# A change to a kernel

A Trainium2 kernel in Tile for eight cores. Each change is traced through the code before it is run; then its result is given, and at the end why.

## The inputs

From the reference program:

~~~python
kernel_name = 'mk_prb_d1_jaxref_r8_18aa20'
~~~

The reference program's inputs, by name, type and shape, before any split over the cores:

~~~text
L0_attn_x: bfloat16 [2, 1024, 256]
L0_attn_wq_down: bfloat16 [256, 192]
L0_attn_wq_nope: bfloat16 [192, 2048]
L0_attn_wq_rope: bfloat16 [192, 1024]
L0_attn_wkv_down: bfloat16 [256, 64]
L0_attn_wv_up: bfloat16 [64, 3072]
L0_attn_wk_nope: bfloat16 [64, 2048]
L0_attn_wk_rope: bfloat16 [64, 1024]
L0_attn_wo: bfloat16 [3072, 256]
L0_ffn_gate_w: bfloat16 [32, 256]
L0_ffn_w_gate_proj: bfloat16 [32, 96, 256]
L0_ffn_w_up_proj: bfloat16 [32, 96, 256]
L0_ffn_w_down_proj: bfloat16 [32, 256, 96]
~~~

## The kernel

This version passes the check below.

~~~python
import numpy as np
import ml_dtypes
import concourse.bass as bass
import concourse.tile as tile
from concourse import mybir
from concourse.kernels.custom_comms.mesh import tile_mesh_allgather_device, tile_mesh_alltoall_device
BF = mybir.dt.bfloat16
F32 = mybir.dt.float32
ACT = mybir.ActivationFunctionType
ALU = mybir.AluOpType
AX = mybir.AxisListType
ET = mybir.EngineType
G4 = ("core_b", "hbm")
CORES = [list(range(8))]
def input_shard_spec():
    return {
        "L0_attn_x": ("core_a", None, None),
        "L0_attn_wq_nope": (None, G4),
        "L0_attn_wq_rope": (None, G4),
        "L0_attn_wv_up": (None, G4),
        "L0_attn_wk_nope": (None, G4),
        "L0_attn_wk_rope": (None, G4),
        "L0_attn_wo": (G4, None),
        "L0_ffn_w_gate_proj": (G4, None, None),
        "L0_ffn_w_up_proj": (G4, None, None),
        "L0_ffn_w_down_proj": (G4, None, None),
    }
def _tables():
    inv = 1.0 / 10000.0 ** (np.arange(0, 64, 2, dtype=np.float32) / np.float32(64))
    fr = np.outer(np.arange(1024, dtype=np.float32), inv).astype(np.float32)
    c = np.cos(fr).T
    s = np.sin(fr).T
    cos = np.concatenate([c, c, c, c], 0)
    sin = np.concatenate([-s, s, -s, s], 0)
    return cos.astype(ml_dtypes.bfloat16), sin.astype(ml_dtypes.bfloat16)
def _consts():
    k = np.zeros((128, 160), np.float32)
    k[:, 0:128] = np.eye(128)
    for r in range(8):
        for p in range(16):
            k[r * 16 + p, 128 + (r // 4) * 16 + p] = 1.0
    return k.astype(ml_dtypes.bfloat16)
def kernel(tc, ins, outs):
    nc = tc.nc
    out = outs[0]
    x = ins["L0_attn_x"]
    SCALE = 1.0 / 192.0**0.5
    RLO, RHI = 1e-30, 1e25
    cos_np, sin_np = _tables()
    cos_d = nc.inline_tensor(cos_np, name="ropecos")
    sin_d = nc.inline_tensor(sin_np, name="ropesin")
    k_d = nc.inline_tensor(_consts(), name="kconsts")
    with (
        tc.tile_pool(name="cst", bufs=1) as cp,
        tc.tile_pool(name="wrk", bufs=3) as wp,
        tc.tile_pool(name="pss", bufs=2, space=bass.MemoryType.PSUM) as psS,
        tc.tile_pool(name="psa", bufs=2, space=bass.MemoryType.PSUM) as psA,
        tc.tile_pool(name="psb", bufs=2, space=bass.MemoryType.PSUM) as psB,
        nc.allow_non_contiguous_dma(reason="weight layouts"),
    ):
        def big():
            return psS.tile([128, 1024], F32, name="s")
        def pa(dt=F32):
            return psA.tile([128, 512 if dt == F32 else 1024], dt, name="a")
        def pb(dt=F32):
            return psB.tile([128, 512 if dt == F32 else 1024], dt, name="b")
        xs = cp.tile([128, 8, 256], BF, name="xs")
        xv = x[0].rearrange("(j p) c -> p j c", p=128)
        nc.sync.dma_start(out=xs[:, 0:4, :], in_=xv[:, 0:4, :])
        nc.sync.dma_start(out=xs[:, 4:8, :], in_=xv[:, 4:8, :])
        kc = cp.tile([128, 160], BF, name="kc")
        nc.scalar.dma_start(out=kc[:], in_=k_d[:, :])
        ident = kc[:, 0:128]
        sel = kc[:, 128:160]
        wqd = cp.tile([128, 2, 192], BF, name="wqd")
        nc.scalar.dma_start(out=wqd[:], in_=ins["L0_attn_wq_down"].rearrange("(h c) r -> c h r", c=128))
        wkn = cp.tile([64, 512], BF, name="wkn")
        nc.sync.dma_start(out=wkn[:], in_=ins["L0_attn_wk_nope"][:, :])
        wqn = cp.tile([96, 2, 512], BF, name="wqn")
        nc.scalar.dma_start(out=wqn[:], in_=ins["L0_attn_wq_nope"].rearrange("(h r) n -> r h n", r=96))
        gw = cp.tile([32, 256], BF, name="gw")
        nc.scalar.dma_start(out=gw[:], in_=ins["L0_ffn_gate_w"][:, :])
        wg = cp.tile([128, 6, 256], BF, name="wg")
        wu = cp.tile([128, 6, 256], BF, name="wu")
        nc.sync.dma_start(out=wg[:], in_=ins["L0_ffn_w_gate_proj"].rearrange("e i c -> (e i) c").rearrange("(p k) c -> p k c", k=6))
        wqr = cp.tile([96, 2, 256], BF, name="wqr")
        nc.sync.dma_start(out=wqr[:], in_=ins["L0_attn_wq_rope"].rearrange("(h r) n -> r h n", r=96))
        wkvd = cp.tile([128, 2, 2, 64], BF, name="wkvd")
        nc.sync.dma_start(out=wkvd[:, :, 0, :], in_=ins["L0_attn_wkv_down"].rearrange("(h c) r -> c h r", c=128))
        wkr = cp.tile([128, 256], BF, name="wkr")
        for lo in (0, 64):
            nc.gpsimd.dma_start(out=wkr[lo:lo + 64, :], in_=ins["L0_attn_wk_rope"][:, :])
        nc.sync.dma_start(out=wu[:], in_=ins["L0_ffn_w_up_proj"].rearrange("e i c -> (e i) c").rearrange("(p k) c -> p k c", k=6))
        cosT = cp.tile([128, 1024], BF, name="cosT")
        sinT = cp.tile([128, 1024], BF, name="sinT")
        nc.sync.dma_start(out=cosT[:], in_=cos_d[:, :])
        nc.sync.dma_start(out=sinT[:], in_=sin_d[:, :])
        wd = cp.tile([128, 2, 8, 96], BF, name="wd")
        for hh in range(2):
            nc.sync.dma_start(out=wd[:, hh, :, :], in_=ins["L0_ffn_w_down_proj"][:, hh * 128:(hh + 1) * 128, :].rearrange("e c i -> c e i"))
        wvu = cp.tile([64, 768], BF, name="wvu")
        nc.gpsimd.dma_start(out=wvu[:], in_=ins["L0_attn_wv_up"][:, :])
        wo = cp.tile([96, 8, 256], BF, name="wo")
        nc.sync.dma_start(out=wo[:], in_=ins["L0_attn_wo"].rearrange("(n d) c -> d n c", d=96))
        mhalf = cp.tile([128, 8], F32, name="mhalf")
        nc.gpsimd.memset(mhalf[:], -0.5)
        va = cp.tile([128, 8, 65], BF, name="va")
        nc.gpsimd.memset(va[:, :, 64:65], 1.0)
        pid = nc.vector.partition_id()
        loc0 = nc.vector.snap((pid % 4) * 8)
        st = cp.tile([128, 8, 6], F32, name="st")
        mv = cp.tile([128, 8, 2], F32, name="mv")
        rstd = cp.tile([128, 8], F32, name="rstd")
        nbias = cp.tile([128, 8], F32, name="nbias")
        xn = cp.tile([128, 8, 256], BF, name="xn")
        xnT = cp.tile([128, 2, 1024], BF, name="xnT")
        wqdT = cp.tile([96, 2, 256], BF, name="wqdT")
        gwT = cp.tile([128, 2, 32], BF, name="gwT")
        wknT = cp.tile([128, 4, 64], BF, name="wknT")
        chT = cp.tile([128, 4, 256], BF, name="chT")
        bq = cp.tile([128, 2, 2, 2, 64], BF, name="bq")
        wqrP = cp.tile([128, 2, 256], BF, name="wqrP")
        wkrP = cp.tile([128, 4, 2, 32], BF, name="wkrP")
        wgT = cp.tile([128, 2, 6, 2, 128], BF, name="wgT")
        wgTf = wgT[:].rearrange("p a b k e -> p (a b k) e")
        wdT = cp.tile([128, 6, 256], BF, name="wdT")
        wvT = cp.tile([96, 2, 4, 64], BF, name="wvT")
        wvo = cp.tile([128, 2, 256], BF, name="wvo")
        latT = cp.tile([128, 1024], BF, name="latT")
        KT = cp.tile([128, 4, 1024], BF, name="KT")
        QT = cp.tile([128, 4, 1024], BF, name="QT")
        hT = cp.tile([128, 6, 1024], BF, name="hT")
        wexp = cp.tile([128, 1024], BF, name="wexp")
        vcopy = lambda o, i: nc.vector.tensor_copy(out=o, in_=i)
        acopy = lambda o, i: nc.scalar.copy(o, i)
        with tc.manual_schedule(engines={ET.PE, ET.Activation, ET.Pool, ET.DVE}):
            def bn(j):
                nc.vector.bn_stats(out=st[:, j, :], in_=xs[:, j, :])
            def ag(j):
                nc.vector.bn_aggr(out=mv[:, j, :], in_=st[:, j, :])
            def rs_(hf):
                sl = slice(4 * hf, 4 * hf + 4)
                nc.vector.tensor_scalar(rstd[:, sl], mv[:, sl, 1], 1e-5, None, ALU.add)
                nc.gpsimd.tensor_tensor(out=rstd[:, sl], in0=rstd[:, sl], in1=mhalf[:, sl], op=ALU.pow)
            def xn_(hf):
                for j in range(4 * hf, 4 * hf + 4):
                    nc.vector.tensor_scalar(xn[:, j, :], xs[:, j, :], mv[:, j, 0:1], rstd[:, j:j + 1], ALU.subtract, ALU.mult)
            def xtrans(hf, ev):
                pt = pa(BF)
                for ch in range(2):
                    for jj in range(4):
                        nc.tensor.transpose(pt[:, ch * 512 + jj * 128: ch * 512 + (jj + 1) * 128], xn[:, 4 * hf + jj, ch * 128:(ch + 1) * 128], ident)
                ev(xnT[:, :, hf * 512:(hf + 1) * 512], pt[:].rearrange("p (a b) -> p a b", a=2))
            blocks = [(w, ch, k) for w in range(2) for k in range(6) for ch in range(2)]
            def wtrans(n0, ev):
                pt = pb(BF)
                for n in range(8):
                    w, ch, k = blocks[n0 + n]
                    nc.tensor.transpose(pt[:, n * 128:(n + 1) * 128], (wg, wu)[w][:, k, ch * 128:(ch + 1) * 128], ident)
                ev(wgTf[:, n0:n0 + 8, :], pt[:].rearrange("p (a b) -> p a b", a=8))
            def wdtrans(k0, nk, ev):
                pt = pb(BF)
                for k in range(nk):
                    for hh in range(2):
                        nc.tensor.transpose(pt[:, k * 256 + hh * 128:k * 256 + (hh + 1) * 128], wd[:, hh, :, :].rearrange("p e (i k) -> p (e i) k", k=6)[:, :, k0 + k], ident)
                ev(wdT[:, k0:k0 + nk, :], pt[:, 0:nk * 256].rearrange("p (a b) -> p a b", a=nk))
            junk = cp.tile([128, 512], BF, name="junk")
            nc.vector.memset(junk[:], 0.0)
            pj = big()
            for i in range(9):
                nc.tensor.matmul(pj[:, 0:512], junk[:, 0:128], junk[:], start=True, stop=True)
            bn(0)
            for j in range(1, 8):
                bn(j)
                ag(j - 1)
                if j == 4:
                    rs_(0)
            ag(7)
            rs_(1)
            xn_(0)
            xn_(1)
            nc.gpsimd.tensor_copy(out=wkvd[:, :, 1, :], in_=wkvd[:, :, 0, :])
            for j in range(2):
                wv_ = wkr[:].rearrange("p (h f j) -> p h f j", h=4, j=2)[:, :, :, j]
                nc.gpsimd.tensor_copy(out=wkrP[:, :, j, :], in_=wv_)
            ptw = pb(BF)
            for ch in range(2):
                for q in range(2):
                    nc.tensor.transpose(ptw[0:96, (q * 2 + ch) * 128:(q * 2 + ch + 1) * 128], wqd[:, ch, q * 96:(q + 1) * 96], ident)
            acopy(wqdT[:].rearrange("p a b -> p (a b)"), ptw[0:96, 0:512])
            ptn = pa(BF)
            for h in range(4):
                nc.tensor.transpose(ptn[:, h * 64: (h + 1) * 64], wkn[:, h * 128:(h + 1) * 128], ident[0:64, 0:64])
            acopy(wknT[:].rearrange("p a b -> p (a b)"), ptn[:, 0:256])
            for i in range(4):
                nc.tensor.matmul(pj[:, 0:512], junk[:, 0:128], junk[:], start=True, stop=True)
            pc = big()
            for h in range(4):
                for q in range(2):
                    nc.tensor.matmul(pc[:, h * 256:(h + 1) * 256], wqn[:, q, h * 128:(h + 1) * 128], wqdT[:, q, :], start=q == 0, stop=q == 1)
            acopy(chT[:], pc[:].rearrange("p (a b) -> p a b", a=4))
            w0 = []
            wtrans(0, lambda o, i: w0.append((o, i)))
            ptg = psS.tile([128, 2048], BF, name="s")
            for ch in range(2):
                nc.tensor.transpose(ptg[:, ch * 32: ch * 32 + 32], gw[:, ch * 128:(ch + 1) * 128], ident[0:32, 0:32])
            vcopy(gwT[:].rearrange("p a b -> p (a b)"), ptg[:, 0:64])
            xtrans(0, acopy)
            pr = pb()
            for ch in range(2):
                for q in range(2):
                    nc.tensor.matmul(pr[:, ch * 256:(ch + 1) * 256], wqdT[:, q, ch * 128:(ch + 1) * 128], wqr[:, q, :], start=q == 0, stop=q == 1)
            xtrans(1, vcopy)
            for j in range(2):
                acopy(wqrP[:].rearrange("p a (h j f) -> p (a h) j f", h=4, j=2)[:, :, j, :],
                      pr[:].rearrange("p (ah f j) -> p ah f j", ah=8, j=2)[:, :, :, j])
            acopy(*w0[0])
        with tc.manual_schedule(engines={ET.SP}):
            pb_ = pa()
            for h in range(4):
                for ch in range(2):
                    o = ch * 256 + (h // 2) * 128 + (1 - h % 2) * 64
                    nc.tensor.matmul(pb_[:, o:o + 64], chT[:, h, ch * 128:(ch + 1) * 128], wknT[:, h, :], start=True, stop=True)
            def unit(u):
                J, k = 1 - u // 6, u % 6
                js = slice(J * 512, (J + 1) * 512)
                pg = pa()
                pu = pb()
                for ch in range(2):
                    nc.tensor.matmul(pg[:], wgT[:, 0, k, ch, :], xnT[:, ch, js], start=ch == 0, stop=ch == 1)
                for ch in range(2):
                    nc.tensor.matmul(pu[:], wgT[:, 1, k, ch, :], xnT[:, ch, js], start=ch == 0, stop=ch == 1)
                th = wp.tile([128, 512], F32, name="th", bufs=3)
                sg = wp.tile([128, 512], BF, name="sg", bufs=3)
                uw = wp.tile([128, 512], BF, name="uw", bufs=8)
                nc.scalar.activation(th[:], pg[:], ACT.Tanh, scale=0.5)
                nc.vector.scalar_tensor_tensor(out=sg[:], in0=th[:], scalar=1.0, in1=pg[:], op0=ALU.add, op1=ALU.mult)
                nc.vector.tensor_tensor(out=uw[:], in0=pu[:], in1=sg[:], op=ALU.mult)
                (nc.vector if u > 9 or u < 1 or u % 2 else nc.gpsimd).tensor_tensor(out=hT[:, k, js], in0=uw[:], in1=wexp[:, js], op=ALU.mult)
            ropes = {}
            def rope_start(which, pair, t2eng=None):
                pp = big()
                for J in range(2):
                    o = pp[:, J * 512:(J + 1) * 512]
                    if which == "k":
                        nc.tensor.matmul(o, wkrP[J * 64:J * 64 + 64, 2 * pair:2 * pair + 2, :, :].rearrange("p a b c -> p (a b c)"), latT[J * 64:J * 64 + 64, J * 512:(J + 1) * 512], start=True, stop=True)
                    else:
                        for ch in range(2):
                            nc.tensor.matmul(o, wqrP[:, ch, pair * 128:(pair + 1) * 128], xnT[:, ch, J * 512:(J + 1) * 512], start=ch == 0, stop=ch == 1)
                raw = wp.tile([128, 1024], BF, name="raw")
                acopy(raw[:], pp[:])
                sw = wp.tile([128, 1024], BF, name="sw")
                for a in range(4):
                    b = a ^ 1
                    (nc.gpsimd if a > 1 and which == "q" and pair == 0 else nc.sync).dma_start(out=sw[b * 32:(b + 1) * 32, :], in_=raw[a * 32:(a + 1) * 32, :])
                t2 = wp.tile([128, 1024], BF, name="t2")
                ropes[which, pair] = (raw, sw, t2)
            def rope_t2(which, pair, eng):
                raw, sw, t2 = ropes[which, pair]
                eng.tensor_tensor(out=t2[:], in0=sw[:], in1=sinT[:], op=ALU.mult)
            def rope_mul(which, pair, eng=None):
                raw, sw, t2 = ropes[which, pair]
                t1 = wp.tile([128, 1024], BF, name="t1", bufs=4)
                (eng or nc.gpsimd).tensor_tensor(out=t1[:], in0=raw[:], in1=cosT[:], op=ALU.mult)
                ropes[which, pair] = (t1, sw, t2)
            def rope_end(which, pair):
                dst = KT if which == "k" else QT
                t1, sw, t2 = ropes[which, pair]
                for q in range(2):
                    s = slice(q * 64, (q + 1) * 64)
                    nc.vector.tensor_tensor(out=dst[s, 2 * pair + q, :], in0=t1[s, :], in1=t2[s, :], op=ALU.add)
            def qabs(pair):
                pp = big()
                for J in range(2):
                    for ch in range(2):
                        nc.tensor.matmul(pp[:, J * 512:(J + 1) * 512], bq[:, ch, pair, :, :].rearrange("p a b -> p (a b)"), xnT[:, ch, J * 512:(J + 1) * 512], start=ch == 0, stop=ch == 1)
                acopy(QT[64:128, 2 * pair, :], pp[64:128, :])
                (vcopy if pair else acopy)(QT[0:64, 2 * pair + 1, :], pp[0:64, :])
            rope_start("q", 0)
            pk = big()
            pl = pa()
            for J in range(2):
                for ch in range(2):
                    nc.tensor.matmul(pk[:, J * 512:(J + 1) * 512], wkvd[:, ch, :, :].rearrange("p a b -> p (a b)"), xnT[:, ch, J * 512:(J + 1) * 512], start=ch == 0, stop=ch == 1)
            for j in range(8):
                for ch in range(2):
                    nc.tensor.matmul(pl[:, j * 32:(j + 1) * 32], xnT[:, ch, j * 128:(j + 1) * 128], gwT[:, ch, :], start=ch == 0, stop=ch == 1)
            lg = cp.tile([128, 8, 32], F32, name="lg")
            vcopy(lg[:].rearrange("p a b -> p (a b)"), pl[:, 0:256])
            acopy(latT[:], pk[:])
            acopy(bq[:].rearrange("p a b c d -> p (a b c d)"), pb_[:])
            rope_start("k", 0)
            for lo in (0, 64):
                hh = KT[lo:lo + 64, :, :].rearrange("p (a b) t -> p a b t", b=2)[:, :, 1 - lo // 64, :]
                nc.gpsimd.dma_start(out=hh, in_=latT[lo:lo + 64, :].unsqueeze(1).broadcast_to([64, 2, 1024]))
            top = cp.tile([128, 8, 8], F32, name="top")
            for j in range(8):
                nc.vector.max(out=top[:, j, :], in_=lg[:, j, :])
            lgl = cp.tile([128, 8, 8], F32, name="lgl")
            vcopy(lgl[:], lg[:, :, bass.ds(loc0, 8)])
            dt_ = cp.tile([128, 8, 16], F32, name="dt_")
            mx = top[:, :, 0:1].broadcast_to([128, 8, 8])
            nc.vector.tensor_tensor(out=dt_[:, :, 0:8], in0=top[:], in1=mx, op=ALU.subtract)
            nc.vector.tensor_tensor(out=dt_[:, :, 8:16], in0=lgl[:], in1=mx, op=ALU.subtract)
            ex = cp.tile([128, 8, 16], F32, name="ex")
            nc.scalar.activation(ex[:], dt_[:], ACT.Exp)
            rope_mul("q", 0)
            rope_mul("k", 0)
            qabs(0)
            msk = cp.tile([128, 8, 8], F32, name="msk")
            nc.vector.tensor_tensor(out=msk[:], in0=lgl[:], in1=top[:, :, 7:8].broadcast_to([128, 8, 8]), op=ALU.is_ge)
            sm = cp.tile([128, 8], F32, name="sm")
            nc.vector.tensor_reduce(out=sm[:], in_=ex[:, :, 0:8], axis=AX.X, op=ALU.add)
            nc.vector.tensor_tensor(out=msk[:], in0=msk[:], in1=ex[:, :, 8:16], op=ALU.mult)
            nc.vector.reciprocal(out=sm[:], in_=sm[:])
            nc.vector.scalar_tensor_tensor(out=msk[:], in0=msk[:], scalar=0.5, in1=sm[:].unsqueeze(2).broadcast_to([128, 8, 8]), op0=ALU.mult, op1=ALU.mult)
            wrep = cp.tile([128, 64, 16], BF, name="wrep")
            vcopy(wrep[:], msk[:].rearrange("p a b -> p (a b)").unsqueeze(2).broadcast_to([128, 64, 16]))
            wtrans(8, acopy)
            wtrans(16, acopy)
            rope_t2("q", 0, nc.vector)
            rope_end("q", 0)
            rope_t2("k", 0, nc.vector)
            rope_end("k", 0)
            pv = pa(BF)
            for i in range(8):
                nc.tensor.transpose(pv[:, i * 64:(i + 1) * 64], latT[0:64, i * 128:(i + 1) * 128], ident[0:64, 0:64])
            acopy(va[:, :, 0:64], pv[:, 0:512].rearrange("p (a b) -> p a b", a=8))
            pt = pa(BF)
            for j in range(8):
                nc.tensor.transpose(pt[:, j * 128:(j + 1) * 128], wrep[:, j * 8:(j + 1) * 8, :].rearrange("p a b -> p (a b)"), ident)
            vcopy(wexp[:], pt[:])
            groups = {
                "B": [[(0, 0), (1, 256), (2, 512), (3, 768)]],
                "J": [[(0, 0), (1, 512)], [(2, 0), (3, 512)], [(4, 0), (5, 512), (7, 896)], [(6, 0)]],
            }
            T0 = {"A": 0, "B": 256, "J": 512}
            TN = {"A": 2, "B": 2, "J": 4}
            loc = {}
            pcs = {}
            ctxn = {}
            cT = {}
            po = {}
            part = {}
            rsall = cp.tile([128, 32], F32, name="rsall")
            rscol = {"J": 0, "B": 16, "A": 24}
            def mask(P, off):
                nc.gpsimd.affine_select(out=P[:, off:off + 128], in_=P[:, off:off + 128], pattern=[[1, 128]], compare_op=ALU.is_ge, fill=0.0, base=0, channel_multiplier=-1)
            def smm(ps, blk, h, i, off):
                t0 = max(T0[blk], 128 * i)
                w = T0[blk] + 128 * TN[blk] - t0
                nc.tensor.matmul(ps[:, off:off + w], KT[:, h, i * 128:(i + 1) * 128], QT[:, h, t0:t0 + w], start=True, stop=True)
                return t0, off + w
            def scores(blk, h, g):
                ps = big()
                P = wp.tile([128, 1024], BF, name="P", bufs=12)
                tot = 0
                for i, off in groups[blk][g]:
                    t0, e = smm(ps, blk, h, i, off)
                    loc[blk, h, i] = (P, off, t0)
                    tot = max(tot, e)
                nc.scalar.activation(P[:, 0:tot], ps[:, 0:tot], ACT.Exp, scale=SCALE)
                for i, off in groups[blk][g]:
                    if 128 * i >= T0[blk]:
                        mask(P, off)
            def scoresA(pair):
                ps = big()
                P = wp.tile([128, 1024], BF, name="P", bufs=12)
                for q in range(2):
                    for i, off in ((0, q * 512), (1, q * 512 + 256)):
                        t0, e = smm(ps, "A", 2 * pair + q, i, off)
                        loc["A", 2 * pair + q, i] = (P, off, t0)
                nc.scalar.activation(P[:].rearrange("p (q s) -> p q s", q=2)[:, :, 0:384], ps[:].rearrange("p (q s) -> p q s", q=2)[:, :, 0:384], ACT.Exp, scale=SCALE)
                for q in range(2):
                    mask(P, q * 512)
                    mask(P, q * 512 + 256)
            def pvmm(blk, h, jjs):
                if (blk, h) not in pcs:
                    pcs[blk, h] = pa()
                pc = pcs[blk, h]
                for jj in jjs:
                    j = T0[blk] // 128 + jj
                    for i in range(j + 1):
                        P, off, t0 = loc[blk, h, i]
                        o = off + 128 * j - t0
                        nc.tensor.matmul(pc[:, jj * 65:jj * 65 + 65], P[:, o:o + 128], va[:, i, :], start=i == 0, stop=i == j)
            def norm(blk, h):
                n = TN[blk]
                if blk not in ctxn:
                    ctxn[blk] = cp.tile([128, n, 256], BF, name="ctxn" + blk)
                    cT[blk] = cp.tile([128, 2, n * 128], BF, name="cT" + blk)
                pcv = pcs[blk, h][:, 0:n * 65].rearrange("p (a b) -> p a b", a=n)
                c0 = rscol[blk] + h * n
                rs = rsall[:, c0:c0 + n]
                nc.vector.reciprocal(out=rs, in_=pcv[:, :, 64])
                nc.vector.tensor_tensor(out=ctxn[blk][:, :, h * 64:(h + 1) * 64], in0=pcv[:, :, 0:64], in1=rs.unsqueeze(2).broadcast_to([128, n, 64]), op=ALU.mult)
            def ctxT(blk, pair):
                n = TN[blk]
                pt = pa(BF)
                for jj in range(n):
                    nc.tensor.transpose(pt[:, jj * 128:(jj + 1) * 128], ctxn[blk][:, jj, pair * 128:(pair + 1) * 128], ident)
                vcopy(cT[blk][:, pair, :], pt[:, 0:n * 128])
            def tailA():
                pc = big()
                pcv = pc[:].rearrange("p (h j b) -> p h j b", h=4, j=2)
                rs = rsall[:, 24:32].rearrange("p (h j) -> p h j", h=4)
                ctxn["A"] = cp.tile([128, 2, 256], BF, name="ctxnA")
                cT["A"] = cp.tile([128, 2, 256], BF, name="cTA")
                cv = ctxn["A"][:].rearrange("p j (h c) -> p h j c", h=4)
                for hp in range(2):
                    for h in (2 * hp, 2 * hp + 1):
                        for j in range(2):
                            for i in range(j + 1):
                                P, off, t0 = loc["A", h, i]
                                o = off + 128 * j - t0
                                nc.tensor.matmul(pcv[:, h, j, 0:65], P[:, o:o + 128], va[:, i, :], start=i == 0, stop=i == j)
                    sl = slice(2 * hp, 2 * hp + 2)
                    nc.vector.reciprocal(out=rs[:, sl, :], in_=pcv[:, sl, :, 64])
                    nc.vector.tensor_tensor(out=cv[:, sl, :, :], in0=pcv[:, sl, :, 0:64], in1=rs[:, sl, :].unsqueeze(3).broadcast_to([128, 2, 2, 64]), op=ALU.mult)
                pt = pa(BF)
                for hp in range(2):
                    for jj in range(2):
                        nc.tensor.transpose(pt[:, hp * 256 + jj * 128:hp * 256 + (jj + 1) * 128], ctxn["A"][:, jj, hp * 128:(hp + 1) * 128], ident)
                    vcopy(cT["A"][:, hp, :], pt[:, hp * 256:(hp + 1) * 256])
            def down(blk, jj):
                po[blk, jj] = pb()
                t = T0[blk] // 128 + jj
                for k in range(6):
                    nc.tensor.matmul(po[blk, jj][:, 0:256], hT[:, k, t * 128:(t + 1) * 128], wdT[:, k, :], start=k == 0, stop=False)
            def proj(blk, jj):
                for pair in range(2):
                    nc.tensor.matmul(po[blk, jj][:, 0:256], cT[blk][:, pair, jj * 128:(jj + 1) * 128], wvo[:, pair, :], start=False, stop=pair == 1)
            XB = {"J0": ("J", 0, 2), "J1": ("J", 2, 2), "B": ("B", 0, 2), "A0": ("A", 0, 1), "A1": ("A", 1, 1)}
            XE = {"B": 4}
            def check_sums():
                okr = cp.tile([128, 32], F32, name="okr")
                okn = cp.tile([128, 1], F32, name="okn")
                part["B"] = cp.tile([128, 516], BF, name="partB")
                nc.vector.tensor_scalar(okr[:], rsall[:], RLO, None, ALU.is_ge)
                nc.vector.scalar_tensor_tensor(out=okr[:], in0=rsall[:], scalar=RHI, in1=okr[:], op0=ALU.is_le, op1=ALU.mult)
                nc.vector.tensor_reduce(out=okn[:], in_=okr[:], axis=AX.X, op=ALU.add)
                nc.vector.tensor_scalar(part["B"][:, 512:516], okn[:].broadcast_to([128, 4]), -1.0, 32.0, ALU.mult, ALU.add)
            def evac(x, q):
                blk, j0, n = XB[x]
                if x not in part:
                    part[x] = cp.tile([128, n * 256 + XE.get(x, 0)], BF, name="part" + x)
                nc.vector.scalar_tensor_tensor(out=part[x][:, q * 256:(q + 1) * 256], in0=xs[:, T0[blk] // 128 + j0 + q, :], scalar=0.25, in1=po[blk, j0 + q][:, 0:256], op0=ALU.mult, op1=ALU.add)
            def finish(x, qs=None):
                blk, j0, n = XB[x]
                for q in qs or range(n):
                    down(blk, j0 + q)
                    proj(blk, j0 + q)
                    evac(x, q)
            got = {}
            red = {}
            every = {}
            def send(x):
                w = XB[x][2] * 256 + XE.get(x, 0)
                if x not in got:
                    got[x] = cp.tile([128, w], BF, name="got" + x)
                tile_mesh_alltoall_device(tc, got[x][:], part[x][:], "R (S p) f -> S (R p) f", replica_groups=CORES, stream=x)
            def reduce(x):
                blk, j0, n = XB[x]
                t0 = T0[blk] + 128 * j0
                h = n * 128
                w = n * 256 + XE.get(x, 0)
                if x not in red:
                    red[x] = cp.tile([32, w], BF, name="red" + x)
                    every[x] = cp.tile([128, 2, w], BF, name="every" + x)
                for q in range(2):
                    e = w if q else h
                    ps = pa() if blk == "A" else big()
                    nc.tensor.matmul(ps[0:32, 0:e - q * h], sel, got[x][:, q * h:e], start=True, stop=True)
                    (vcopy if q and (blk in "AB" or x == "J1") else acopy)(red[x][:, q * h:e], ps[0:32, 0:e - q * h])
                tile_mesh_allgather_device(tc, every[x][:], red[x][:], "R (b p) f -> S (R p) b f", {"b": 2}, replica_groups=CORES, stream=x + "g")
            def store(x, eng=None, bs=(0, 1)):
                blk, j0, n = XB[x]
                t0 = T0[blk] + 128 * j0
                eng = eng or nc.sync
                if n == 1:
                    eng.dma_start(out=out[:, t0:t0 + 128, :].rearrange("b p c -> p b c"), in_=every[x][:, :, 0:256])
                else:
                    for b in bs:
                        (nc.gpsimd if b and x == "B" else eng).dma_start(out=out[b, t0:t0 + 256, :].rearrange("(j p) c -> p j c", p=128), in_=every[x][:, b, 0:512].rearrange("p (j c) -> p j c", j=2))
            def exact_attention():
                Qf = QT[:].rearrange("p h t -> p (h t)")
                Kf = KT[:].rearrange("p h t -> p (h t)")
                with tc.For_i(0, 4, 1) as h:
                    for j in range(8):
                        blk = "A" if j < 2 else "B" if j < 4 else "J"
                        jj = j - T0[blk] // 128
                        w = 128 * (j + 1)
                        ps = big()
                        for s0 in range(0, w, 512):
                            e = min(w, s0 + 512)
                            nc.tensor.matmul(ps[:, s0:e], Qf[:, bass.ds(h * 1024 + j * 128, 128)], Kf[:, bass.ds(h * 1024 + s0, e - s0)], start=True, stop=True)
                        sc = wp.tile([128, 1024], F32, name="sc", bufs=2)
                        vcopy(sc[:, 0:w], ps[:, 0:w])
                        nc.gpsimd.affine_select(out=sc[:, j * 128:w], in_=sc[:, j * 128:w], pattern=[[-1, 128]], compare_op=ALU.is_ge, fill=-3.4e38, base=0, channel_multiplier=1)
                        mx_ = wp.tile([128, 1], F32, name="mx_")
                        nc.vector.tensor_reduce(out=mx_[:], in_=sc[:, 0:w], axis=AX.X, op=ALU.max)
                        nc.vector.tensor_scalar(sc[:, 0:w], sc[:, 0:w], mx_[:], None, ALU.subtract)
                        P = wp.tile([128, 1024], BF, name="P", bufs=12)
                        nc.scalar.activation(P[:, 0:w], sc[:, 0:w], ACT.Exp, scale=SCALE)
                        pt = pa(BF)
                        for i in range(j + 1):
                            nc.tensor.transpose(pt[:, i * 128:(i + 1) * 128], P[:, i * 128:(i + 1) * 128], ident)
                        PT = wp.tile([128, 1024], BF, name="P", bufs=12)
                        vcopy(PT[:, 0:w], pt[:, 0:w])
                        pc = pa()
                        for i in range(j + 1):
                            nc.tensor.matmul(pc[:, 0:65], PT[:, i * 128:(i + 1) * 128], va[:, i, :], start=i == 0, stop=i == j)
                        ri = wp.tile([128, 1], F32, name="ri")
                        nc.vector.reciprocal(out=ri[:], in_=pc[:, 64:65])
                        nc.vector.tensor_scalar(ctxn[blk][:, jj, bass.ds(h * 64, 64)], pc[:, 0:64], ri[:], None, ALU.mult)
                for blk in ("J", "B", "A"):
                    ctxT(blk, 0)
                    ctxT(blk, 1)
                for x in XB:
                    finish(x)
                    send(x)
                    reduce(x)
                    store(x, nc.gpsimd if XB[x][2] == 2 else nc.sync)
            def wvprep1():
                pt = pb(BF)
                for h in range(4):
                    for q in range(2):
                        nc.tensor.transpose(pt[0:96, (q * 4 + h) * 64:(q * 4 + h + 1) * 64], wvu[:, h * 192 + q * 96:h * 192 + (q + 1) * 96], ident[0:64, 0:64])
                vcopy(wvT[:].rearrange("p q h l -> p (q h l)"), pt[0:96, 0:512])
            def wvprep2():
                pw = pa()
                for h in range(4):
                    for q in range(2):
                        nc.tensor.matmul(pw[(h % 2) * 64:(h % 2) * 64 + 64, (h // 2) * 256:(h // 2 + 1) * 256], wvT[:, q, h, :], wo[:, 2 * h + q, :], start=q == 0, stop=q == 1)
                acopy(wvo[:].rearrange("p a b -> p (a b)"), pw[:])
            wvprep1()
            wdtrans(0, 4, acopy)
            rope_start("q", 1)
            rope_t2("q", 1, nc.gpsimd)
            rope_start("k", 1)
            rope_t2("k", 1, nc.gpsimd)
            fill = {
                (0, 2): [lambda: rope_mul("q", 1)],
                (0, 3): [lambda: rope_mul("k", 1)],
                (1, 0): [lambda: qabs(1), lambda: wdtrans(4, 2, acopy)],
                (2, 1): [wvprep2],
            }
            fu = {(0, 0): 0, (0, 1): 1, (0, 2): 2, (0, 3): 3, (1, 0): 4, (1, 2): 5, (1, 3): 6, (2, 0): 7, (2, 2): 8, (2, 3): 9, (3, 0): 10, (3, 2): 11}
            fill.setdefault((1, 0), []).extend([lambda: rope_end("q", 1)])
            fill.setdefault((1, 1), []).extend([lambda: rope_end("k", 1)])
            for h in range(4):
                for g in range(4):
                    scores("J", h, g)
                    if h > 0 and g == 1:
                        pvmm("J", h - 1, [0, 1])
                    if h > 0 and g == 2:
                        pvmm("J", h - 1, [2, 3])
                        norm("J", h - 1)
                    for f in fill.get((h, g), []):
                        f()
                    if (h, g) in fu:
                        unit(fu[h, g])
                if h == 2:
                    ctxT("J", 0)
            scoresA(0)
            pvmm("J", 3, [0, 1])
            scoresA(1)
            pvmm("J", 3, [2, 3])
            norm("J", 3)
            scores("B", 0, 0)
            scores("B", 1, 0)
            tailA()
            scores("B", 2, 0)
            ctxT("J", 1)
            scores("B", 3, 0)
            for h in range(4):
                pvmm("B", h, [0, 1])
                norm("B", h)
            finish("J0")
            send("J0")
            finish("J1")
            send("J1")
        with tc.manual_schedule(engines={ET.PE, ET.Activation, ET.DVE}):
            reduce("J0")
            store("J0", bs=(0,))
            ctxT("B", 0)
            ctxT("B", 1)
            check_sums()
            finish("B", [0])
            reduce("J1")
            store("J1", bs=(0,))
            store("J0", bs=(1,))
            store("J1", bs=(1,))
            finish("B", [1])
            send("B")
            finish("A0")
            send("A0")
            finish("A1")
            send("A1")
            reduce("B")
            reduce("A0")
            reduce("A1")
            store("B")
            store("A0")
            store("A1", nc.scalar)
        ones = cp.tile([128, 1], BF, name="ones")
        nc.gpsimd.memset(ones[:], 1.0)
        pf = pb()
        nc.tensor.matmul(pf[0:1, 0:2], ones[:], every["B"][:, :, 512], start=True, stop=True)
        bad = cp.tile([1, 1], mybir.dt.int32, name="bad")
        badf = cp.tile([1, 1], F32, name="badf")
        nc.vector.tensor_reduce(out=badf[:], in_=pf[0:1, 0:2], axis=AX.X, op=ALU.add)
        vcopy(bad[:], badf[:])
        nbad = nc.values_load(bad[:], skip_runtime_bounds_check_because="only compared with zero, never used as an address")
        with tc.If(nbad > 0):
            exact_attention()
~~~

## The check

Each version is built for the chip and then run in the instruction-level simulator with its race detector on. The run must end, and the outputs must be finite and agree with the reference within bounds. A version can fail by a data race, a semaphore race, a deadlock, NaN or inf, wrong values, a read of memory that it has not written, or a refusal by the build. The simulator fills memory that was never written with NaN and refuses most reads of bytes that still belong to an earlier tile. Tile gives a tile its slot at its first write; tiles of one tag take their slots in the order in which the code first writes them, while other ready work may be reordered; a deadlock over slots is found when the kernel is built.

## Change 1, to the kernel above

~~~diff
--- before.py
+++ after.py
@@ -586,8 +586,10 @@
             ctxT("B", 0)
             ctxT("B", 1)
             check_sums()
-            finish("B", [0])
+            down("B", 0)
+            proj("B", 0)
             reduce("J1")
+            evac("B", 0)
             store("J1", bs=(0,))
             store("J0", bs=(1,))
             store("J1", bs=(1,))
~~~

### Trace

1. The diff has one hunk in the last `manual_schedule` block.
   - `finish("B", [0])` is replaced by `down("B", 0)` and `proj("B", 0)`. They touch `po["B", 0]` (pool psB, tag "b"), `hT`, `wdT`, `cT["B"]` and `wvo`.
   - `evac("B", 0)` is added after `reduce("J1")`. It touches `part["B"]` columns 0:256, `xs[:, 2, :]` and `po["B", 0][:, 0:256]`.

2. Is any call lost or doubled? `finish` runs `for q in qs or range(n)`. The list `[0]` is truthy, so the old call ran q = 0 with j0 = 0: `down("B", 0)`, `proj("B", 0)`, `evac("B", 0)`. All three appear exactly once in the new text with the same arguments. `finish("B", [1])` is untouched. Only the place of `evac` differs.

3. PE order. Before, PE ran down (6 matmuls), proj (2 matmuls), then the two `sel` matmuls of `reduce("J1")`. The moved `evac` is a `nc.vector` instruction, so the PE sequence is identical. The group on `po["B", 0]` starts at k = 0 (`start=k == 0`) and ends at pair 1 (`stop=pair == 1`), so it is closed before the `sel` matmuls begin. Their flags act on another bank: `ps = pa() if blk == "A" else big()` with blk "J" gives tag "s". The Trainium skill's PSUM page says a starting matmul clears bits in its own bank only, so the finished sum stays whole.

4. PSUM slots. Does holding `po["B", 0]` longer starve tag "b"? psB has 2 slots of one bank. `reduce("J1")` draws two `big()` tiles and no `pb()`. The earlier "b" tiles `po["J", 2]` and `po["J", 3]` come from `finish("J1")`, whose evacs are in the previous block. The next `pb()` is in `down("B", 1)`, written after `evac("B", 0)`; even without that it has the other slot. For `down("A", 0)` the slot of `po["B", 0]` is needed, and its reader `evac("B", 0)` stands well before it in DVE order. This closes.

5. Tag "s" slots. `reduce("J0")` uses two tiles, read by `acopy` at q = 0 and `acopy` at q = 1 (x is "J0"). `reduce("J1")` takes the next two: q = 0 columns 0:256 read by `acopy`, q = 1 columns 256:512 read by `vcopy`, since `x == "J1"`. None of these readers waits on `evac("B", 0)`.

6. DVE order, the one real alteration. New order: the `vcopy`s of `ctxT("B", 0)` and `ctxT("B", 1)`, `check_sums`, the `vcopy` into `red["J1"][:, 256:512]`, then `evac("B", 0)`. Can it cycle? The `vcopy` waits for the `sel` matmul, which waits for `got["J1"]`, filled by `send("J1")`. That send reads `part["J1"]`, written by `finish("J1")` in the previous block. No link leads to `part["B"]` or `po["B", 0]`. On the PE side the `sel` matmul follows `proj("B", 0)`, which needs `cT["B"]` from `vcopy`s that precede it on DVE. No cycle forms. All eight cores run this text, so a peer's J1 data likewise never waits on its B evac. The bodies of the mesh helpers are left out, but their order among sends and reduces is unchanged.

7. Data of `evac`. Is `part["B"]` the right width at that point? `check_sums` allocates it as `[128, 516]` and writes columns 512:516; `evac` finds "B" in `part` and skips allocation. It writes 0:256, then q = 1 writes 256:512, and `send("B")` comes after both. The 516 columns match `w` = 2·256 + 4. `xs` index is 256//128 + 0 + 0 = 2, as before; `xs` is not written after load. All bytes are written before the send reads them.

8. Operands and banks. The `scalar_tensor_tensor` has one PSUM tensor input, `po`, and one SBUF input, so the one-PSUM-input rule in the Trainium skill's PSUM page holds. While `evac` reads its "b" bank, PE may be writing the other "b" slot; psS takes 4 banks, psA 2, psB 2, all disjoint. `evac` depends on the last proj matmul through the tile dependency Tile tracks, so the PE write is complete before the read.

9. SBUF. No tile is added and no size grows; `red["J1"]` and `every["J1"]` are separate bufs=1 tiles by name.

10. Weighing: the riskiest access is the later read of `po["B", 0]` across `reduce("J1")`. It is closed by `ps = pa() if blk == "A" else big()`, which keeps reduce out of tag "b", and by `evac("B", 0)` preceding `finish("B", [1])` and `send("B")`. The effect is a delay of one DVE instruction. The version is expected to pass.

Verdict before the run: it passes the check (chance of passing: 95 in 100).

### Result

The version passed the check.

## Why change 1 passed

A near version read memory that it had not written, or went out of bounds:

~~~text
concourse.bass_interp.WorkerFailure: Worker process crashed during simulation: 2 (exit code 1), 3 (exit code 1), 4 (exit code 1), 5 (exit code 1), 6 (exit code 1), 7 (exit code 1)
Worker 2 raised RuntimeError: Attempt to read data for sbuf tensor partB_1132 (id: 146) accessed memory that's potentially conflicting with
- partB_1125 (line 446, id: 143)
(The other workers' errors are in this exception's `raised`, and on stderr.)
~~~

From that version to this one:

~~~diff
--- before.py
+++ after.py
@@ -586,4 +586,5 @@
             ctxT("B", 0)
             ctxT("B", 1)
+            check_sums()
             down("B", 0)
             proj("B", 0)
@@ -593,5 +594,4 @@
             store("J0", bs=(1,))
             store("J1", bs=(1,))
-            check_sums()
             finish("B", [1])
             send("B")
~~~

The easiest break was the double ownership of `part["B"]`. `check_sums` always makes the tile: `part["B"] = cp.tile([128, 516], BF, name="partB")`. `evac` makes one only `if x not in part`. Here `check_sums()` still stands before the moved `evac("B", 0)`, so `evac` reuses that tile. One 516-column tile receives 512:516, then 0:256, then 256:512, and `send("B")` reads it afterwards.

In the near version `check_sums()` came after `store("J1", bs=(1,))`, with `evac("B", 0)` already traced. `evac` therefore made the first partB tile and wrote 0:256. `check_sums` then replaced the dictionary entry with a second tile of the same name in a pool with `bufs=1`. `evac("B", 1)` wrote 256:512 of the second, leaving its 0:256 unwritten. The message names the pair: a read of partB_1132 meets bytes of partB_1125. The reading access is likely `send("B")`.

The deciding rule is the code's unconditional assignment, together with one slot per name and the check's refusal to read another tile's bytes.

The delayed evacuation also holds: `reduce("J1")` draws its two PSUM tiles from `big()`, not tag "b".

The trace in hindsight. The forecast was right. Step 7 decided it: `check_sums` allocates the 516-column tile, `evac` "skips allocation", and 4 + 256 + 256 columns are written before `send("B")`. Step 10 ranked the read of `po["B", 0]` as the riskiest access; the near version's run shows that the order of `check_sums` and `evac` was the more fragile point. Step 6 rested partly on the left-out bodies of the mesh helpers, and said so. The pass settles its cycle doubt and step 4's slot doubt for the build and simulator; a chip run is not run.

To carry over. When an evacuation that lazily creates a buffer is moved past a helper that assigns the same dictionary entry unconditionally, check which runs first, so that every column lands in the one tile that is later sent.
